# A change to a kernel

A Trainium2 kernel in raw Bass. Each change is traced through the code before it is run; then its result is given, and at the end why.

## The inputs

From the reference program:

~~~python
kernel_name = 'mk_cond_seq_d4_seqx_r8_96ba7b'
~~~

The reference program's inputs, by name, type and shape:

~~~text
x: float32 [16, 128, 128]
itok_B_0_7: int32 [16]
itok_B_6_14: int32 [16]
condB_theta: float32 [16]
condB_phi: float32 [16]
itok_B_0_15: int32 [16]
L0_cond_Wi: float32 [8, 128, 512]
L0_cond_bi: float32 [8, 512]
L0_cond_Wo: float32 [8, 512, 128]
L0_cond_bo: float32 [8, 128]
L0_cond_gamma: float32 [8, 128]
L0_cond_beta: float32 [8, 128]
L1_cond_ln_g: float32 [128]
L1_cond_ln_b: float32 [128]
L1_cond_subj_emb: float32 [32, 64]
L1_cond_hyp_w1: float32 [64, 128]
L1_cond_hyp_b1: float32 [128]
L1_cond_hyp_w2: float32 [128, 128]
L1_cond_hyp_b2: float32 [128]
L1_cond_sty_w1: float32 [128, 64]
L1_cond_sty_b1: float32 [64]
L1_cond_sty_w2: float32 [64, 256]
L1_cond_sty_b2: float32 [256]
L1_cond_router_w: float32 [128, 8]
L1_cond_exp_w1: float32 [8, 128, 512]
L1_cond_exp_b1: float32 [8, 512]
L1_cond_exp_w2: float32 [8, 512, 128]
L1_cond_exp_b2: float32 [8, 128]
L3_cond_down_W: float32 [32, 128]
L3_cond_down_b: float32 [32]
L3_cond_up_W: float32 [128, 32]
L3_cond_up_b: float32 [128]
L3_cond_expert_W: float32 [16, 32, 32]
L3_cond_expert_b: float32 [16, 32]
L3_cond_domain_emb: float32 [16, 32]
L3_cond_ln_gamma: float32 [128]
L3_cond_ln_beta: float32 [128]
~~~

## The kernel

This version passes the check below. Parts that the changes do not touch are left out, as marked.

~~~python
from contextlib import ExitStack
import concourse.bass as bass
from concourse import mybir
F32 = mybir.dt.float32
BF16 = mybir.dt.bfloat16
I32 = mybir.dt.int32
U32 = mybir.dt.uint32
ALU = mybir.AluOpType
ACT = mybir.ActivationFunctionType
AX = mybir.AxisListType
P = 128
ROUND = 12582912.0
TWO_PI_HI = 6.28125
# ... lines 14 to 32 stand in the diff
    NG = NB // GS
    GW = GS * D
    TOPK = 2
    NROW = NB * S
    BLOCKS = (TOPK * NROW + E1 * (P - 1)) // P
# ... lines 38 to 41 left out
    y_dram = nc.dram_tensor("expert_rows", (TOPK * NROW, D), F32, kind="Internal").ap()
    with ExitStack() as ctx:
        def sb(name, shape, dt=F32):
            return ctx.enter_context(nc.sbuf_tensor(name, shape, dt))
        def sem(name):
            return ctx.enter_context(nc.semaphore(name))
        bank = [ctx.enter_context(nc.psum_tensor(f"bank{i}", [P, 512], F32)) for i in range(8)]
        ident = sb("ident", [P, P])
        upper = sb("upper", [P, P], BF16)
        ones_bf = sb("ones_bf", [P, P], BF16)
        ones_row = sb("ones_row", [1, NB])
# ... lines 53 to 59 left out
        ids = sb("ids", [NS, 3, NB], I32)
# ... lines 61 to 63 left out
        valid = sb("valid", [NS, NB])
        invalid = sb("invalid", [NS, NB])
# ... lines 66 to 88 stand in the diff
        hyp_d = sb("hyp_d", [SM, NB])
# ... lines 90 to 93 left out
        g_pos = sb("g_pos", [P, NB])
# ... lines 95 to 101 stand in the diff
        wi = w0_place[:, 0].rearrange("p (s f) -> p s f", s=4)
        wo = w0_place[:, 1].rearrange("p (s c d) -> p s c d", s=4, c=FC)
        tab0 = sb("tab0", [P, 3, E0, D])
        act0 = sb("act0", [P, 2, FC, P])
        x_bo = sb("x_bo", [P, 2, GS, D])
        r0 = sb("r0", [P, 2, GS, D])
        z0 = sb("z0", [P, 2, GS, D])
        zg = sb("zg", [P, 2, GS, D])
# ... lines 110 to 116 left out
        hT = sb("hT", [P, 2, GW])
# ... lines 118 to 152 left out
        b2_tab = sb("b2_tab", [P, E1, D])
        got = sb("got", [P, 4, D])
        gotT = sb("gotT", [P, 2, P])
# ... lines 156 to 183 stand in the diff
        st3 = sb("st3", [P, GS, 6])
# ... lines 185 to 197 stand in the diff
        l_y = [sem(f"l_y{g}") for g in range(NG)]
        k_pool = sem("k_pool")
        k_dve = sem("k_dve")
        v_ids = sem("v_ids")
        p_pro = sem("p_pro")
        v_pro = sem("v_pro")
# ... lines 204 to 207 left out
        v_rot = sem("v_rot")
        vc = sem("vc")
# ... lines 210 to 239 left out
        v_gate = sem("v_gate")
        gat = [sem(f"gat{i}") for i in range(4)]
        sca = [sem(f"sca{i}") for i in range(4)]
# ... lines 243 to 246 left out
        a_hid = sem("a_hid")
# ... lines 248 to 261 stand in the diff
        g_o3 = sem("g_o3")
        s_out = [sem(f"s_out{i}") for i in range(2)]
        class Chain:
            def __init__(self, eng, s):
                self.eng, self.s, self.n = eng, s, 0
            def do(self, ins):
                self.n += 1
                return ins.then_inc(self.s, 1)
# ... lines 270 to 293 stand in the diff
                    sp.wait_ge(p_down, b - 3)
                sp.dma_start(wi[:, b % 4, :], l0_wi[bass.ds(e, 1)].rearrange("o h i -> h (o i)"))\
# ... lines 296 to 307 stand in the diff
                    sp.dma_start(w2[:, i], exp_w2[i].rearrange("(c p) d -> p c d", p=P)).then_inc(l_w1, 16)
            sp.dma_start(b2_tab[:], exp_b2.rearrange("(o e) d -> o e d", o=1).to_broadcast([P, E1, D]))\
                .then_inc(l_w1, 16)
            sp.wait_ge(v_ids, 1)
# ... lines 312 to 325 stand in the diff
                    .then_inc(s_out[g % 2], 16)
            for i in range(2):
                sp.wait_ge(s_out[i], 16 * NG // 2)
        @block.gpsimd
# ... lines 330 to 336 stand in the diff
            pool.wait_ge(k_pool, 4)
            g_.affine_select(out=ident[:], in_=ident[:], compare_op=ALU.not_equal, fill=1.0, base=0,
# ... lines 339 to 357 stand in the diff
                pool.wait_ge(l_x[g], 16)
                if g >= 2:
                    pool.wait_ge(v_r0, g - 1)
                for k in range(GS):
# ... lines 362 to 365 left out
                    last.then_inc(g_xbo, 1)
# ... lines 367 to 402 left out
            def scatter(n):
                pool.wait_ge(v_y, n + 1)
                g_.indirect_dma_start(y_dram, bass.IndirectOffsetOnAxis(ap=dest_i[:, n:n + 1], axis=0),
                                      y_blk[:, n % 4, :], None,
                                      bounds_check=TOPK * NROW - 1, oob_is_err=False)\
                    .then_inc(sca[n % 4], 16)
            for n in range(3):
                gather(n)
            for n in range(BLOCKS + LAG):
                if n + 3 < BLOCKS:
# ... lines 413 to 430 stand in the diff
            def shift3(g):
                pool.wait_ge(v_zg3, g + 1)
# ... lines 433 to 447 stand in the diff
            def store_rows(g):
# ... lines 449 to 451 left out
                a_.activation(h_row[:, g % 2], bank[7][:], ACT.Copy).then_inc(a_hrow, 1)
# ... lines 453 to 481 stand in the diff
                if b >= 2:
                    act.wait_ge(p_down, b - 1)
                for c in range(FC):
                    last = a_.activation(act0[:, b % 2, c, :], bank[1 + b % 2][:, c * P:(c + 1) * P], ACT.Gelu,
                                         bias=cols[:, bass.ds(e * FC + (R_BI + c), 1)])
                last.then_inc(a_gelu, 1)
# ... lines 488 to 493 left out
            for i in range(4):
                act.wait_ge(p_m3, i + 1)
                a_.activation(m3[0:A, GS * i:GS * (i + 1), :], bank[1 + i][0:A, :], ACT.Copy).then_inc(a_m3, 1)
            for n in range(BLOCKS):
# ... lines 498 to 503 left out
                for c in range(FC):
# ... lines 505 to 520 stand in the diff
            def mm(out_, lhsT, rhs, start=True, stop=True):
                return t_.matmul(out_, lhsT, rhs, start=start, stop=stop)
            def x_transposes(g):
                pe.wait_ge(l_x[g], 16)
                if g >= 1:
                    pe.wait_ge(v_xT, g)
                for k in range(GS):
# ... lines 528 to 553 stand in the diff
                if b >= 2:
                    pe.wait_ge(a_gelu, b - 1)
                for c in range(FC):
                    last = mm(bank[1 + b % 2][:, c * P:(c + 1) * P], wi[:, b % 4, c * P:(c + 1) * P],
                              xT[:, (b // GS) % 2, (b % GS) * P:(b % GS + 1) * P])
                last.then_inc(p_up, 1)
            def down(b):
                g, k = divmod(b, GS)
                pe.wait_ge(a_gelu, b + 1)
                if k == 0 and g >= 2:
                    pe.wait_ge(v_r0, g - 1)
                for c in range(FC):
                    last = mm(bank[3 + g % 2][:, k * P:(k + 1) * P], act0[:, b % 2, c, :], wo[:, b % 4, c, :],
                              start=(c == 0), stop=(c == FC - 1))
                last.then_inc(p_down, 1)
            def z_transposes(g):
                pe.wait_ge(v_z1, GS * (g + 1))
# ... lines 571 to 577 stand in the diff
            def route(g):
                pe.wait_ge(v_hT, g + 1)
                if g >= 1:
# ... lines 581 to 589 stand in the diff
            for b in range(NB):
                if b % GS == 2 and b // GS + 1 < NG:
# ... lines 592 to 597 left out
                if b % GS == 1 and b >= 2 * GS + 1:
# ... lines 599 to 608 stand in the diff
            mm(bank[6][:, 128:256], upper[:], both[:].rearrange("p e t -> p (e t)"))
            mm(bank[6][:, 256:384], ones_bf[:], both[:].rearrange("p e t -> p (e t)")).then_inc(p_rank, 1)
# ... lines 611 to 621 stand in the diff
                last = mm(bank[5][:, 0:2 * BLOCKS], hot_in[:, j, :],
                          hot_blk[:, j].rearrange("p a n -> p (a n)"), start=(j == 0), stop=(j == KT - 1))
            last.then_inc(p_inv, 1)
            pe.wait_ge(a_m3, 4)
            pe.wait_ge(v_idx, 1)
            pe.wait_ge(a_hrow, NG)
            pe.wait_ge(l_w1, 16 * (2 * E1 + 1))
# ... lines 629 to 642 left out
            def blk_down(n, e):
# ... lines 644 to 650 left out
                last.then_inc(p_y, 1)
            rows_T(0)
            for n in range(BLOCKS + LAG):
# ... lines 654 to 657 left out
                if n + 1 < BLOCKS:
                    rows_T(n + 1)
# ... lines 660 to 692 stand in the diff
            ch = Chain(dve, vc)
            do, settle = ch.do, ch.settle
            dve.wait_ge(k_pool, 4)
# ... lines 696 to 702 stand in the diff
            do(v_.tensor_scalar(id3_clip[:], ids_f[:, 2, :], 0.0, float(E3 - 1), ALU.max, ALU.min))
            do(v_.tensor_scalar(invalid[:], ids_f[:, 2, :], 0.0, None, ALU.is_ge))
            do(v_.tensor_scalar(pick_subj[:], ids_f[:, 1, :], part_f[0:NS, 0:1], None, ALU.is_equal))
# ... lines 706 to 708 left out
            do(v_.tensor_scalar(pick_l3[:], id3_clip[0:E3, :], part_f[0:E3, 0:1], None, ALU.is_equal))
            do(v_.scalar_tensor_tensor(out=valid[:], in0=ids_f[:, 2, :], scalar=float(E3), in1=invalid[:],
# ... lines 711 to 719 stand in the diff
            do(v_.tensor_scalar(turns[:], turns[:], -ROUND, None, ALU.add))
# ... lines 721 to 727 left out
            v_.tensor_scalar(arg[:], arg[:], PI, -PI, ALU.min, ALU.max).then_inc(v_arg, 1)
            def evac_xT(g):
                dve.wait_ge(p_xT, g + 1)
# ... lines 731 to 750 stand in the diff
            v_.scalar_tensor_tensor(out=g_abs[:], in0=g_pre[:], scalar=-1.0, in1=g_pre[:],
# ... lines 752 to 772 stand in the diff
                    do(v_.bn_stats(st[:, kind, k, :], src(k)))
# ... lines 774 to 777 left out
            def l0_sum(g):
                dve.wait_ge(p_down, GS * (g + 1))
                dve.wait_ge(g_xbo, GS * (g + 1))
                v_.tensor_tensor(r0[:, g % 2].rearrange("p k d -> p (k d)"), bank[3 + g % 2][:],
                                 x_bo[:, g % 2].rearrange("p k d -> p (k d)"), ALU.add).then_inc(v_r0, 1)
# ... lines 783 to 863 left out
            l1_norm(NG - 1)
            top2(NG - 2)
# ... lines 866 to 878 stand in the diff
            flat = lambda t: t[:].rearrange("p e t -> p (e t)")
            do(v_.tensor_copy(flat(tot), bank[6][:, 256:384]))
# ... lines 881 to 950 left out
            def gate_values():
# ... lines 952 to 963 left out
                for c in range(TOPK):
                    last = v_.tensor_tensor(gates[:, c, :], soft[:, :, c], soft_s[:, 3, :], ALU.mult)
# ... lines 966 to 971 stand in the diff
                    dve.wait_ge(p_u, n - 1)
                v_.tensor_copy(gotT[:, n % 2, :], bank[6 + n % 2][:, 0:P]).then_inc(v_gT, 1)
# ... lines 974 to 986 left out
            for n in range(BLOCKS + LAG):
# ... lines 988 to 992 left out
                if n >= LAG:
                    m = n - LAG
                    dve.wait_ge(p_y, m + 1)
                    if m >= 4:
                        dve.wait_ge(sca[m % 4], 16 * (m // 4))
# ... lines 998 to 1010 stand in the diff
                                               scalar=gates[:, 0, t:t + 1], in1=x1[:, t, :],
# ... lines 1012 to 1089 stand in the diff
~~~

## The check

Each version is built for the chip and then run in the instruction-level simulator with its race detector on. The run must end, and the outputs must be finite and agree with the reference within bounds. A version can fail by a data race, a semaphore race, a deadlock, NaN or inf, wrong values, a read of memory that it has not written, or a refusal by the build. The simulator fills memory that was never written with NaN and refuses most reads of bytes that still belong to an earlier tile.

## Change 1, to the kernel above

~~~diff
--- before.py
+++ after.py
@@ -14,19 +14,22 @@
 TWO_PI_LO = 0.0019353071795864769
 PI = 3.1415925
 FAR = 1.0e6
-def conditional_layers_kernel(nc, x, id_l0, id_l1, theta, phi, id_l3,
-                              l0_wi, l0_bi, l0_wo, l0_bo, l0_gamma, l0_beta,
-                              ln_g, ln_b, subj_emb, hyp_w1, hyp_b1, hyp_w2, hyp_b2,
-                              sty_w1, sty_b1, sty_w2, sty_b2, router_w,
-                              exp_w1, exp_b1, exp_w2, exp_b2,
-                              down_w, down_b, up_w, up_b, l3_w, l3_b, l3_emb, l3_gamma, l3_beta,
-                              out):
+def small_layout(sizes):
+    at, cols = {}, 0
+    for name, width in sizes:
+        at[name] = (cols, width)
+        cols += width
+    return at, cols
+SMALL = (("angle", 16), ("sign", 1), ("l0_bi", 32), ("exp_b1", 32), ("hyp_b1", 1), ("hyp_b2", 1), ("sty_b1", 1),
+         ("sty_b2", 2), ("ln_g", 1), ("ln_b", 1), ("down_b", 1), ("emb", 64), ("hyp_w1", 128),
+         ("hyp_w2", 128), ("sty_w1", 64), ("sty_w2", 256), ("router_w", 8),
+         ("down_T", 32), ("down_T_swapped", 32), ("up_T", 128), ("l3_b", 32), ("l3_emb", 32))
+def conditional_layers_kernel(nc, x, ids3, l0_wi, l0_wo, l0_rows, small_in, exp_w1, exp_w2, exp_b2,
+                              l3_w, l3_rows, out):
     NB, S, D = x.shape
     E0, _, FF = l0_wi.shape
     E1 = exp_w1.shape[0]
-    NS, SE = subj_emb.shape
-    SH = hyp_w1.shape[1]
-    SM = sty_w1.shape[1]
+    NS, SE, SH, SM = 32, 64, 128, 64
     E3, A, _ = l3_w.shape
     FC = FF // P
     GS = 4
@@ -66,23 +69,26 @@
         pick_subj = sb("pick_subj", [NS, NB])
         pick_l3 = sb("pick_l3", [E3, NB])
         pick_l3_valid = sb("pick_l3_valid", [E3, NB])
+        at, small_cols = small_layout(SMALL)
+        assert small_cols == small_in.shape[1]
+        small = sb("small", [P, small_cols])
+        col = {name: first for name, (first, _) in at.items()}
+        part = lambda name, rows: small[0:rows, at[name][0]:at[name][0] + at[name][1]]
+        cols = small
         R_BI, R_B1, R_H1, R_H2, R_S1, R_S2, R_LG, R_LB, R_DB = (
-            0, E0 * FC, E0 * FC + E1 * FC, E0 * FC + E1 * FC + 1, E0 * FC + E1 * FC + 2,
-            E0 * FC + E1 * FC + 3, E0 * FC + E1 * FC + 5, E0 * FC + E1 * FC + 6, E0 * FC + E1 * FC + 7)
-        NR = R_DB + 1
-        rows = sb("rows", [NR, P])
-        cols = sb("cols", [P, NR])
-        angle = sb("angle", [P, 2, NB])
-        arg = sb("arg", [P, 4, NB])
-        turns = sb("turns", [P, 4, NB])
-        trig = sb("trig", [P, 4, NB])
-        rot_same = sb("rot_same", [P, NB, 4])
-        rot_swap = sb("rot_swap", [P, NB, 4])
-        emb_sb = sb("emb_sb", [NS, SE])
-        hw1 = sb("hw1", [SE, SH])
-        hw2 = sb("hw2", [SH, SH])
-        sw1 = sb("sw1", [SH, SM])
-        sw2 = sb("sw2", [SM, 2 * D])
+            col[n] for n in ("l0_bi", "exp_b1", "hyp_b1", "hyp_b2", "sty_b1", "sty_b2", "ln_g", "ln_b", "down_b"))
+        S_SIGN = col["sign"]
+        angle = part("angle", P)
+        arg = sb("arg", [P, 2, NB])
+        turns = sb("turns", [P, 2, NB])
+        trig = sb("trig", [P, 2, NB])
+        rot_same = sb("rot_same", [P, NB])
+        rot_swap = sb("rot_swap", [P, NB])
+        emb_sb = part("emb", NS)
+        hw1 = part("hyp_w1", SE)
+        hw2 = part("hyp_w2", SH)
+        sw1 = part("sty_w1", SH)
+        sw2 = part("sty_w2", SM)
         hyp_a = sb("hyp_a", [SE, NB])
         hyp_b = sb("hyp_b", [SH, NB])
         hyp_c = sb("hyp_c", [SH, NB])
@@ -95,7 +101,7 @@
         film_g = sb("film_g", [P, NB])
         film_b = sb("film_b", [P, NB])
         g_sq = sb("g_sq", [P, 1])
-        rw = sb("rw", [P, E1])
+        rw = part("router_w", P)
         x_sb = sb("x_sb", [P, NB, D])
         xT = sb("xT", [P, 2, GW])
         w0_place = sb("w0_place", [P, 2, 4 * FF])
@@ -156,28 +162,26 @@
         w1_now = sb("w1_now", [P, 2, FF])
         hid = sb("hid", [P, 2, FC, P])
         y_blk = sb("y_blk", [P, 4, D])
-        dw = sb("dw", [A, D])
-        dwT = sb("dwT", [P, A])
-        uw = sb("uw", [P, A])
-        uwT = sb("uwT", [A, D])
-        ub = sb("ub", [1, D])
+        dwT = part("down_T", P)
+        dwT_sw = part("down_T_swapped", P)
+        uwT = part("up_T", A)
         w3 = sb("w3", [A, NB, A])
         w3v = sb("w3v", [A, NB, A])
         eye3 = sb("eye3", [A, NB, A])
-        b3 = sb("b3", [E3, A])
-        e3 = sb("e3", [E3, A])
+        b3 = part("l3_b", E3)
+        e3 = part("l3_emb", E3)
         c3 = sb("c3", [A, NB])
         bias3 = sb("bias3", [NB, D])
         m3 = sb("m3", [A + 1, NB, D])
-        g3 = sb("g3", [P, D])
-        be3 = sb("be3", [P, D])
+        rows3 = sb("rows3", [P, 3, D])
+        g3, be3, ub = rows3[:, 0, :], rows3[:, 1, :], rows3[0:1, 2, :]
         assert NG * TOPK * GS * D == 2 * 4 * FF
         y_in = w0_place[:].rearrange("p a f -> p (a f)").rearrange("p (g k t d) -> p g k t d", g=NG, k=TOPK, t=GS)
-        u_a, u_b, t_same, t_swap = x_bo, z0, zg, r0
-        xr = sb("xr", [P, 2, GS, D])
-        xrT = xT
+        u_a, u_b, uT, rot = x_bo, z0, xT, x_sb
+        rot_diag = sb("rot_diag", [P, D])
+        dw_rot = sb("dw_rot", [P, NB, A])
+        dw_tmp = sb("dw_tmp", [P, NB, A])
         a3 = sb("a3", [A + 1, 2, GW])
-        r3 = sb("r3", [P, 2, GS, D])
         z3 = sb("z3", [P, 2, GS, D])
         zg3 = sb("zg3", [P, 2, GS, D])
         o3 = sb("o3", [P, 2, GS, D])
@@ -185,13 +189,13 @@
         mv3 = sb("mv3", [P, 2, GS, 2])
         ve3 = sb("ve3", [P, 2, GS])
         rs3 = sb("rs3", [P, 2, GS])
+        nmr3 = sb("nmr3", [P, 2, GS])
         l_ids = sem("l_ids")
         l_x = [sem(f"l_x{g}") for g in range(NG)]
         l_w0 = [sem(f"l_w0_{s}") for s in range(4)]
         l_tab0 = sem("l_tab0")
-        l_rows = sem("l_rows")
         l_small = sem("l_small")
-        l_ang = sem("l_ang")
+        l_rows3 = sem("l_rows3")
         l_w1 = sem("l_w1")
         l_w3 = sem("l_w3")
         l_m3 = sem("l_m3")
@@ -248,14 +252,14 @@
         p_y = sem("p_y")
         v_y = sem("v_y")
         v_u3 = sem("v_u3")
-        g_swap = sem("g_swap")
-        v_xr = sem("v_xr")
-        p_xrT = sem("p_xrT")
-        a_xrT = sem("a_xrT")
+        p_uT = sem("p_uT")
+        a_uT = sem("a_uT")
         p_dn3 = sem("p_dn3")
         a_gelu3 = sem("a_gelu3")
+        p_res3 = sem("p_res3")
         p_up3 = sem("p_up3")
-        v_r3 = sem("v_r3")
+        v_nmr3 = sem("v_nmr3")
+        a_z3 = sem("a_z3")
         v_var3 = sem("v_var3")
         g_rstd3 = sem("g_rstd3")
         v_zg3 = sem("v_zg3")
@@ -270,24 +274,17 @@
             def settle(self):
                 self.eng.wait_ge(self.s, self.n)
         block = ctx.enter_context(nc.Block())
+        y_v = y_dram.rearrange("(k t p) d -> p k t d", k=TOPK, p=P)
         row = lambda ap: ap.rearrange("(o n) -> o n", o=1)
         pro = bank[7]
-        c0 = NR
+        c0 = 0
         q_se, q_h1, q_h2, q_s1, q_ga, q_be = (pro[:, c0 + NB * i:c0 + NB * (i + 1)] for i in range(6))
-        q_dwT = bank[5][:, 0:A]
-        q_c3 = bank[5][:, A:A + NB]
-        q_uwT = bank[5][:, A + NB:A + NB + D]
+        q_c3 = bank[5][:, 0:NB]
         q_bias3 = bank[0][0:NB, 0:D]
         @block.sync
         def _(sp):
-            sp.dma_start(ids[:, 0, :], row(id_l0).to_broadcast([NS, NB])).then_inc(l_ids, 16)
-            sp.dma_start(ids[:, 1, :], row(id_l1).to_broadcast([NS, NB])).then_inc(l_ids, 16)
-            sp.dma_start(ids[:, 2, :], row(id_l3).to_broadcast([NS, NB])).then_inc(l_ids, 16)
-            def load_x(g):
-                sp.dma_start(x_sb[:, GS * g:GS * (g + 1), :],
-                             x[GS * g:GS * (g + 1)].rearrange("b s d -> s b d")).then_inc(l_x[g], 16)
-            load_x(0)
-            sp.wait_ge(l_ids, 48)
+            sp.dma_start(ids[:].rearrange("p k b -> p (k b)"), row(ids3).to_broadcast([NS, 3 * NB])).then_inc(l_ids, 16)
+            sp.wait_ge(l_ids, 16)
             for b in range(NB):
                 e = sp.value_load(ids[0:1, 0, b:b + 1], min_val=0, max_val=E0 - 1)
                 if b >= 4:
@@ -296,12 +293,6 @@
                     .then_inc(l_w0[b % 4], 16)
                 sp.dma_start(wo[:, b % 4, :, :], l0_wo[bass.ds(e, 1)].rearrange("o (c p) h -> p (o c) h", p=P))\
                     .then_inc(l_w0[b % 4], 16)
-                if b < NG - 1:
-                    load_x(b + 1)
-                if b == 0:
-                    for i, t in enumerate((l0_bo, l0_gamma, l0_beta)):
-                        sp.dma_start(tab0[:, i], t.rearrange("(o e) d -> o e d", o=1).to_broadcast([P, E0, D]))\
-                            .then_inc(l_tab0, 16)
                 if b >= NB - E1:
                     i = b - (NB - E1)
                     sp.dma_start(w1[:, i, :], exp_w1[i]).then_inc(l_w1, 16)
@@ -312,14 +303,12 @@
             for b in range(NB):
                 e = sp.value_load(id3_clip_i[0:1, b:b + 1], min_val=0, max_val=E3 - 1)
                 sp.dma_start(w3[:, b, :], l3_w[bass.ds(e, 1)].rearrange("o p a -> p (o a)")).then_inc(l_w3, 16)
-            sp.wait_ge(v_pro, 10)
+            sp.wait_ge(v_pro, 7)
             sp.dma_start(m3[A:A + 1, :, :], bias3[:]).then_inc(l_m3, 16)
             for i in range(4):
                 sp.wait_ge(sca[i], 16 * len(range(i, BLOCKS, 4)))
-            y_v = y_dram.rearrange("(k t p) d -> p k t d", k=TOPK, p=P)
             for g in range(NG):
-                for k in range(TOPK):
-                    sp.dma_start(y_in[:, g, k], y_v[:, k, GS * g:GS * (g + 1), :]).then_inc(l_y[g], 16)
+                sp.dma_start(y_in[:, g, 0], y_v[:, 0, GS * g:GS * (g + 1), :]).then_inc(l_y[g], 16)
             for g in range(NG):
                 sp.wait_ge(g_o3, g + 1)
                 sp.dma_start(out[GS * g:GS * (g + 1)].rearrange("b s d -> s b d"), o3[:, g % 2])\
@@ -330,7 +319,7 @@
         def _(pool):
             g_ = nc.gpsimd
             ch = Chain(pool, gc)
-            g_.memset(rows[:], 0.0).then_inc(k_pool, 1)
+            g_.memset(ones_row[:], 1.0).then_inc(k_pool, 1)
             g_.memset(ident[:], 0.0).then_inc(k_pool, 1)
             g_.iota(col_i[:], [[1, P]], base=0, channel_multiplier=0).then_inc(k_pool, 1)
             g_.iota(part_i[:], [[0, 1]], base=0, channel_multiplier=1).then_inc(k_pool, 1)
@@ -339,19 +328,18 @@
                              pattern=[[-1, P]], channel_multiplier=1).then_inc(k_pool, 1)
             g_.memset(minus_half[:], -0.5).then_inc(k_pool, 1)
             g_.memset(ones_bf[:], 1.0).then_inc(k_pool, 1)
-            g_.memset(ones_row[:], 1.0).then_inc(k_pool, 1)
             g_.memset(scan_mask[:], 1.0).then_inc(k_pool, 1)
             g_.memset(a3[:], 1.0).then_inc(k_pool, 1)
-            pool.wait_ge(k_pool, 10)
+            pool.wait_ge(k_pool, 9)
             g_.affine_select(out=upper[:], in_=ones_bf[:], compare_op=ALU.is_gt, fill=0.0, base=0,
                              pattern=[[1, P]], channel_multiplier=-1).then_inc(k_pool, 1)
             g_.memset(scan_mask[:, :, 0:1], 0.0).then_inc(k_pool, 1)
             g_.memset(eye3[:], 0.0).then_inc(k_pool, 1)
-            pool.wait_ge(k_pool, 13)
+            pool.wait_ge(k_pool, 12)
             g_.affine_select(out=eye3[:], in_=eye3[:], compare_op=ALU.not_equal, fill=1.0, base=0,
                              pattern=[[0, NB], [-1, A]], channel_multiplier=1).then_inc(k_pool, 1)
-            pool.wait_ge(l_ids, 48)
-            pool.wait_ge(l_tab0, 48)
+            pool.wait_ge(l_ids, 16)
+            pool.wait_ge(l_tab0, 16)
             def expert_row(b):
                 return pool.value_load(ids[0:1, 0, b:b + 1], min_val=0, max_val=E0 - 1)
             def add_bo(g):
@@ -413,18 +401,7 @@
                     gather(n + 3)
                 if n >= LAG:
                     scatter(n - LAG)
-            pool.wait_ge(v_rot, 1)
-            def swap(g):
-                for k in range(GS):
-                    b = GS * g + k
-                    pool.wait_ge(v_u3, b + 1)
-                    if g >= 2:
-                        pool.wait_ge(v_xr, g - 1)
-                    g_.tensor_tensor(t_swap[:, g % 2, k, :].rearrange("p (q j) -> p q j", j=4),
-                                     u_b[:, g % 2, k, :].rearrange("p (q j) -> p q j", j=4),
-                                     rot_swap[:, b:b + 1, :].to_broadcast([P, D // 4, 4]), ALU.mult)\
-                        .then_inc(g_swap, 1)
-            def norm3(g):
+            def power3(g):
                 pool.wait_ge(v_var3, g + 1)
                 g_.tensor_tensor(rs3[:, g % 2, :], ve3[:, g % 2, :], minus_half[:, 0:GS], ALU.pow)\
                     .then_inc(g_rstd3, 1)
@@ -433,15 +410,14 @@
                 if g >= 2:
                     pool.wait_ge(s_out[g % 2], 16 * (g // 2))
                 g_.tensor_tensor(o3[:, g % 2], zg3[:, g % 2],
-                                 be3[:].rearrange("p (o d) -> p o d", o=1).to_broadcast([P, GS, D]), ALU.add)\
+                                 be3.rearrange("p (o d) -> p o d", o=1).to_broadcast([P, GS, D]), ALU.add)\
                     .then_inc(g_o3, 1)
-            pool.wait_ge(l_small, 16 * 13)
-            for g in range(NG + 1):
-                if g < NG:
-                    swap(g)
-                if g >= 1:
-                    norm3(g - 1)
-                    shift3(g - 1)
+            pool.wait_ge(l_rows3, 16)
+            power3(0)
+            for g in range(NG):
+                if g + 1 < NG:
+                    power3(g + 1)
+                shift3(g)
         @block.scalar
         def _(act):
             a_ = nc.scalar
@@ -453,29 +429,24 @@
                 act.wait_ge(a_hrow, g + 1)
                 act.dma_start(h_dram.rearrange("(t p) d -> p t d", p=P)[:, GS * g:GS * (g + 1), :], h_row[:, g % 2])\
                     .then_inc(st_h[g % 2], 16)
-            act.dma_start(angle[:, 0, :], row(theta).to_broadcast([P, NB])).then_inc(l_ang, 16)
-            act.dma_start(angle[:, 1, :], row(phi).to_broadcast([P, NB])).then_inc(l_ang, 16)
-            act.wait_ge(k_pool, 1)
-            for at, v, n in ((R_BI, l0_bi.rearrange("e (c p) -> (e c) p", p=P), E0 * FC),
-                             (R_B1, exp_b1.rearrange("e (c p) -> (e c) p", p=P), E1 * FC),
-                             (R_S2, sty_b2.rearrange("(c p) -> c p", p=P), 2)):
-                act.dma_start(rows[at:at + n, :], v).then_inc(l_rows, 16)
-            for at, v, n in ((R_H1, hyp_b1, SH), (R_H2, hyp_b2, SH), (R_S1, sty_b1, SM),
-                             (R_LG, ln_g, D), (R_LB, ln_b, D), (R_DB, down_b, A)):
-                act.dma_start(rows[at:at + 1, 0:n], row(v)).then_inc(l_rows, 16)
-            for dst, src in ((emb_sb[:], subj_emb), (hw1[:], hyp_w1), (hw2[:], hyp_w2), (sw1[:], sty_w1),
-                             (sw2[:], sty_w2), (rw[:], router_w), (dw[:], down_w), (uw[:], up_w),
-                             (ub[:], row(up_b)), (b3[:], l3_b), (e3[:], l3_emb),
-                             (g3[:], row(l3_gamma).to_broadcast([P, D])),
-                             (be3[:], row(l3_beta).to_broadcast([P, D]))):
-                act.dma_start(dst, src).then_inc(l_small, 16)
+            def load_x(g):
+                act.dma_start(x_sb[:, GS * g:GS * (g + 1), :],
+                              x[GS * g:GS * (g + 1)].rearrange("b s d -> s b d")).then_inc(l_x[g], 16)
+            load_x(0)
+            act.dma_start(small[:], small_in).then_inc(l_small, 16)
+            act.dma_start(tab0[:].rearrange("p i e d -> p (i e d)"),
+                          row(l0_rows.rearrange("i e d -> (i e d)")).to_broadcast([P, 3 * E0 * D])).then_inc(l_tab0, 16)
+            for g in range(1, NG):
+                load_x(g)
+            act.dma_start(rows3[:].rearrange("p i d -> p (i d)"),
+                          row(l3_rows.rearrange("i d -> (i d)")).to_broadcast([P, 3 * D])).then_inc(l_rows3, 16)
             act.wait_ge(v_arg, 1)
             a_.activation(trig[:], arg[:], ACT.Sin).then_inc(a_trig, 1)
             act.wait_ge(v_soft_in, 1)
             a_.activation(g_exp[:], g_abs[:], ACT.Exp, scale=-1.0).then_inc(ac, 1)
             act.wait_ge(ac, 1)
             a_.activation(g_ln[:], g_exp[:], ACT.Ln, bias=1.0).then_inc(a_soft, 1)
-            act.wait_ge(v_pro, 1)
+            act.wait_ge(l_ids, 16)
             for b in range(NB):
                 e = act.value_load(ids[0:1, 0, b:b + 1], min_val=0, max_val=E0 - 1)
                 act.wait_ge(p_up, b + 1)
@@ -505,16 +476,36 @@
                     last = a_.activation(hid[:, n % 2, c, :], bank[n % 2][:, c * P:(c + 1) * P], ACT.Relu,
                                          bias=cols[:, bass.ds(e * FC + (R_B1 + c), 1)])
                 last.then_inc(a_hid, 1)
+            for i in range(4):
+                act.wait_ge(sca[i], 16 * len(range(i, BLOCKS, 4)))
             for g in range(NG):
-                act.wait_ge(p_xrT, g + 1)
-                if g >= 2:
-                    act.wait_ge(p_dn3, g - 1)
-                a_.activation(xrT[:, g % 2, :], bank[0 + g % 2][:], ACT.Copy).then_inc(a_xrT, 1)
+                act.dma_start(y_in[:, g, 1], y_v[:, 1, GS * g:GS * (g + 1), :]).then_inc(l_y[g], 16)
+            def evac_uT(g):
+                act.wait_ge(p_uT, g + 1)
+                if g >= 2:
+                    act.wait_ge(p_res3, g - 1)
+                a_.activation(uT[:, g % 2, :], bank[g % 2][:], ACT.Copy).then_inc(a_uT, 1)
+            def gelu3(g):
                 act.wait_ge(p_dn3, g + 1)
                 if g >= 2:
                     act.wait_ge(p_up3, g - 1)
                 a_.activation(a3[0:A, g % 2, :], bank[2 + g % 2][0:A, :], ACT.Gelu,
                               bias=cols[0:A, R_DB:R_DB + 1]).then_inc(a_gelu3, 1)
+            def norm3(g):
+                act.wait_ge(v_nmr3, g + 1)
+                if g >= 2:
+                    act.wait_ge(v_zg3, g - 1)
+                for k in range(GS):
+                    last = a_.activation(z3[:, g % 2, k, :], bank[4 + g][:, k * P:(k + 1) * P], ACT.Identity,
+                                         bias=nmr3[:, g % 2, k:k + 1], scale=rs3[:, g % 2, k:k + 1])
+                last.then_inc(a_z3, 1)
+            evac_uT(0)
+            gelu3(0)
+            for g in range(1, NG):
+                evac_uT(g)
+                gelu3(g)
+                norm3(g - 1)
+            norm3(NG - 1)
         @block.tensor
         def _(pe):
             t_ = nc.tensor
@@ -528,26 +519,21 @@
                     last = t_.transpose(bank[0][:, k * P:(k + 1) * P], x_sb[:, GS * g + k, :], ident[:])
                 last.then_inc(p_xT, 1)
             pe.wait_ge(k_pool, 5)
-            pe.wait_ge(l_rows, 16 * 9)
-            t_.transpose(pro[:, 0:NR], rows[:], ident[0:NR, 0:NR]).then_inc(p_pro, 1)
             x_transposes(0)
-            pe.wait_ge(l_small, 16 * 13)
+            pe.wait_ge(l_small, 16)
             pe.wait_ge(v_ids, 1)
+            mm(q_se[0:SE], emb_sb, pick_subj[:]).then_inc(p_pro, 1)
             pe.wait_ge(v_pro, 1)
-            mm(q_se[0:SE], emb_sb[:], pick_subj[:]).then_inc(p_pro, 1)
+            mm(q_h1[0:SH], hw1, hyp_a[:]).then_inc(p_pro, 1)
             pe.wait_ge(v_pro, 2)
-            mm(q_h1[0:SH], hw1[:], hyp_a[:]).then_inc(p_pro, 1)
+            mm(q_h2[0:SH], hw2, hyp_b[:]).then_inc(p_pro, 1)
             pe.wait_ge(v_pro, 3)
-            mm(q_h2[0:SH], hw2[:], hyp_b[:]).then_inc(p_pro, 1)
+            mm(q_s1[0:SM], sw1, hyp_c[:]).then_inc(p_pro, 1)
             pe.wait_ge(v_pro, 4)
-            mm(q_s1[0:SM], sw1[:], hyp_c[:]).then_inc(p_pro, 1)
-            pe.wait_ge(v_pro, 5)
             mm(q_ga, sw2[:, 0:D], hyp_d[:])
             mm(q_be, sw2[:, D:2 * D], hyp_d[:]).then_inc(p_pro, 1)
-            t_.transpose(q_dwT, dw[:], ident[0:A, 0:A])
-            t_.transpose(q_uwT[0:A], uw[:], ident[:])
-            mm(q_c3[0:A], b3[:], pick_l3_valid[:], stop=False)
-            mm(q_c3[0:A], e3[:], pick_l3[:], start=False).then_inc(p_pro, 1)
+            mm(q_c3[0:A], b3, pick_l3_valid[:], stop=False)
+            mm(q_c3[0:A], e3, pick_l3[:], start=False).then_inc(p_pro, 1)
             def up(b):
                 pe.wait_ge(v_xT, b // GS + 1)
                 pe.wait_ge(l_w0[b % 4], 32 * (b // 4 + 1))
@@ -571,7 +557,7 @@
                 if g >= 1:
                     pe.wait_ge(v_hT, g)
                 else:
-                    pe.wait_ge(v_pro, 9)
+                    pe.wait_ge(v_pro, 6)
                 for k in range(GS):
                     last = t_.transpose(bank[5][:, k * P:(k + 1) * P], z1[:, g % 2, k, :], ident[:])
                 last.then_inc(p_zT, 1)
@@ -581,9 +567,9 @@
                     pe.wait_ge(a_hrow, g)
                     pe.wait_ge(v_top, g)
                 else:
-                    pe.wait_ge(v_pro, 9)
-                for k in range(GS):
-                    mm(bank[6][:, k * E1:(k + 1) * E1], hT[:, g % 2, k * P:(k + 1) * P], rw[:])
+                    pe.wait_ge(v_pro, 6)
+                for k in range(GS):
+                    mm(bank[6][:, k * E1:(k + 1) * E1], hT[:, g % 2, k * P:(k + 1) * P], rw)
                 for k in range(GS):
                     last = t_.transpose(bank[7][:, k * P:(k + 1) * P], hT[:, g % 2, k * P:(k + 1) * P], ident[:])
                 last.then_inc(p_rt, 1)
@@ -599,10 +585,11 @@
                     route(b // GS - 2)
             down(NB - 1)
             route(NG - 2)
-            pe.wait_ge(v_pro, 9)
+            pe.wait_ge(v_pro, 6)
             pe.wait_ge(v_xT, NG)
-            mm(q_bias3, c3[:], uwT[:], stop=False)
-            mm(q_bias3, ones_row[:], ub[:], start=False).then_inc(p_pro, 1)
+            pe.wait_ge(l_rows3, 16)
+            mm(q_bias3, c3[:], uwT, stop=False)
+            mm(q_bias3, ones_row[:], ub, start=False).then_inc(p_pro, 1)
             z_transposes(NG - 1)
             route(NG - 1)
             pe.wait_ge(v_top, NG)
@@ -611,11 +598,11 @@
             pe.wait_ge(v_w3, 1)
             pe.wait_ge(v_r0, NG)
             for b in range(NB):
-                last = mm(bank[1 + b // GS][0:A, (b % GS) * D:(b % GS + 1) * D], w3v[:, b, :], uwT[:])
+                last = mm(bank[1 + b // GS][0:A, (b % GS) * D:(b % GS + 1) * D], w3v[:, b, :], uwT)
                 if b % GS == GS - 1:
                     last.then_inc(p_m3, 1)
             pe.wait_ge(v_hot, 1)
-            pe.wait_ge(v_pro, 10)
+            pe.wait_ge(v_pro, 7)
             for j in range(KT):
                 if j % 8 == 0 and j:
                     pe.wait_ge(v_hot, j // 8 + 1)
@@ -660,33 +647,41 @@
                 if n >= LAG:
                     blk_down(n - LAG, e)
             def l3_T(g):
-                pe.wait_ge(v_xr, g + 1)
-                if g >= 2:
-                    pe.wait_ge(a_xrT, g - 1)
-                for k in range(GS):
-                    last = t_.transpose(bank[g % 2][:, k * P:(k + 1) * P], xr[:, g % 2, k, :], ident[:])
-                last.then_inc(p_xrT, 1)
+                pe.wait_ge(v_u3, GS * (g + 1))
+                if g >= 2:
+                    pe.wait_ge(a_uT, g - 1)
+                for k in range(GS):
+                    last = t_.transpose(bank[g % 2][:, k * P:(k + 1) * P], u_b[:, g % 2, k, :], ident[:])
+                last.then_inc(p_uT, 1)
             def l3_down(g):
-                pe.wait_ge(a_xrT, g + 1)
+                pe.wait_ge(a_uT, g + 1)
                 if g >= 2:
                     pe.wait_ge(a_gelu3, g - 1)
-                mm(bank[2 + g % 2][0:A, :], dwT[:], xrT[:, g % 2, :]).then_inc(p_dn3, 1)
+                for k in range(GS):
+                    last = mm(bank[2 + g % 2][0:A, k * P:(k + 1) * P], dw_rot[:, GS * g + k, :],
+                              uT[:, g % 2, k * P:(k + 1) * P])
+                last.then_inc(p_dn3, 1)
             def l3_up(g):
+                for k in range(GS):
+                    ks = slice(k * P, (k + 1) * P)
+                    last = mm(bank[4 + g][:, ks], uT[:, g % 2, ks], rot[:, GS * g + k, :],
+                              start=(k == 0), stop=False)
+                last.then_inc(p_res3, 1)
                 pe.wait_ge(a_gelu3, g + 1)
-                if g >= 2:
-                    pe.wait_ge(v_r3, g - 1)
-                for k in range(GS):
-                    last = mm(bank[4 + g % 2][:, k * P:(k + 1) * P], a3[:, g % 2, k * P:(k + 1) * P],
-                              m3[:, GS * g + k, :])
+                for k in range(GS):
+                    ks = slice(k * P, (k + 1) * P)
+                    last = mm(bank[4 + g][:, ks], a3[:, g % 2, ks], m3[:, GS * g + k, :], start=False,
+                              stop=(k == GS - 1))
                 last.then_inc(p_up3, 1)
             pe.wait_ge(l_m3, 16)
             pe.wait_ge(v_y, BLOCKS)
-            for g in range(NG + 1):
-                if g < NG:
-                    l3_T(g)
-                    l3_down(g)
-                if g >= 1:
-                    l3_up(g - 1)
+            pe.wait_ge(v_rot, 1)
+            l3_T(0)
+            for g in range(NG):
+                l3_down(g)
+                l3_up(g)
+                if g + 1 < NG:
+                    l3_T(g + 1)
         @block.vector
         def _(dve):
             v_ = nc.vector
@@ -696,7 +691,7 @@
             v_.tensor_copy(col_f[:], col_i[:]).then_inc(k_dve, 1)
             v_.tensor_copy(col_bf[:], col_i[:]).then_inc(k_dve, 1)
             v_.tensor_copy(part_f[:], part_i[:]).then_inc(k_dve, 1)
-            dve.wait_ge(l_ids, 48)
+            dve.wait_ge(l_ids, 16)
             do(v_.tensor_copy(ids_f[:], ids[:]))
             settle()
             dve.wait_ge(k_dve, 3)
@@ -711,9 +706,9 @@
                                        op0=ALU.is_lt, op1=ALU.mult))
             settle()
             v_.tensor_scalar(invalid[:], valid[:], -1.0, 1.0, ALU.mult, ALU.add).then_inc(v_ids, 1)
-            dve.wait_ge(l_ang, 32)
-            do(v_.tensor_copy(arg[:, 0:4:2, :], angle[:]))
-            do(v_.tensor_scalar(arg[:, 1:4:2, :], angle[:], 1.5707963267948966, None, ALU.add))
+            dve.wait_ge(l_small, 16)
+            do(v_.tensor_copy(arg[:, 0, :], angle))
+            do(v_.tensor_scalar(arg[:, 1, :], angle, 1.5707963267948966, None, ALU.add))
             settle()
             do(v_.tensor_scalar(turns[:], arg[:], 0.15915494309189535, ROUND, ALU.mult, ALU.add))
             settle()
@@ -731,20 +726,17 @@
                 if g >= 2:
                     dve.wait_ge(p_up, GS * (g - 1))
                 v_.tensor_copy(xT[:, g % 2, :], bank[0][:]).then_inc(v_xT, 1)
+            evac_xT(0)
             dve.wait_ge(p_pro, 1)
-            v_.tensor_copy(cols[:], pro[:, 0:NR]).then_inc(v_pro, 1)
-            evac_xT(0)
+            v_.tensor_copy(hyp_a[:], q_se[0:SE]).then_inc(v_pro, 1)
             dve.wait_ge(p_pro, 2)
-            v_.tensor_copy(hyp_a[:], q_se[0:SE]).then_inc(v_pro, 1)
+            v_.tensor_scalar(hyp_b[:], q_h1, cols[:, R_H1:R_H1 + 1], 0.0, ALU.add, ALU.max).then_inc(v_pro, 1)
             dve.wait_ge(p_pro, 3)
-            dve.wait_ge(v_pro, 2)
-            v_.tensor_scalar(hyp_b[:], q_h1, cols[:, R_H1:R_H1 + 1], 0.0, ALU.add, ALU.max).then_inc(v_pro, 1)
+            v_.tensor_scalar(hyp_c[:], q_h2, cols[:, R_H2:R_H2 + 1], None, ALU.add).then_inc(v_pro, 1)
             dve.wait_ge(p_pro, 4)
-            v_.tensor_scalar(hyp_c[:], q_h2, cols[:, R_H2:R_H2 + 1], None, ALU.add).then_inc(v_pro, 1)
-            dve.wait_ge(p_pro, 5)
             v_.tensor_scalar(hyp_d[:], q_s1[0:SM], cols[0:SM, R_S1:R_S1 + 1], 0.0, ALU.add, ALU.max)\
                 .then_inc(v_pro, 1)
-            dve.wait_ge(p_pro, 6)
+            dve.wait_ge(p_pro, 5)
             do(v_.tensor_scalar(g_pre[:], q_ga, cols[:, R_S2:R_S2 + 1], None, ALU.add))
             v_.tensor_scalar(film_b[:], q_be, cols[:, R_S2 + 1:R_S2 + 2], None, ALU.add).then_inc(v_pro, 1)
             settle()
@@ -752,21 +744,14 @@
                                     op0=ALU.mult, op1=ALU.max).then_inc(v_soft_in, 1)
             do(v_.tensor_scalar(g_pos[:], g_pre[:], 0.0, 1e-8, ALU.max, ALU.add))
             do(v_.tensor_tensor(g_sq[:], cols[:, R_LG:R_LG + 1], cols[:, R_LG:R_LG + 1], ALU.mult))
-            dve.wait_ge(p_pro, 7)
-            v_.tensor_copy(dwT[:], q_dwT).then_inc(v_pro, 1)
-            v_.tensor_copy(uwT[:], q_uwT[0:A]).then_inc(v_pro, 1)
+            dve.wait_ge(p_pro, 6)
             v_.tensor_copy(c3[:], q_c3[0:A]).then_inc(v_pro, 1)
             settle()
             dve.wait_ge(a_soft, 1)
             do(v_.tensor_tensor(film_g[:], g_pos[:], g_ln[:], ALU.add))
             dve.wait_ge(a_trig, 1)
-            for j in range(4):
-                do(v_.tensor_copy(rot_same[:, :, j], trig[:, 2 * (j // 2) + 1, :]))
-                last = v_.tensor_scalar(rot_swap[:, :, j], trig[:, 2 * (j // 2), :], 1.0 if j % 2 else -1.0,
-                                        None, ALU.mult)
-                if j < 3:
-                    do(last)
-            last.then_inc(v_rot, 1)
+            do(v_.tensor_copy(rot_same[:], trig[:, 1, :]))
+            do(v_.tensor_scalar(rot_swap[:], trig[:, 0, :], small[:, S_SIGN:S_SIGN + 1], None, ALU.mult))
             settle()
             def stats(kind, src):
                 for k in range(GS):
@@ -866,13 +851,13 @@
             row_stats(NG - 1)
             film_h(NG - 1)
             dve.wait_ge(l_w3, 16 * NB)
-            dve.wait_ge(k_pool, 14)
+            dve.wait_ge(k_pool, 13)
             over_a = lambda v: v[0:A, :].rearrange("p (b o) -> p b o", o=1).to_broadcast([A, NB, A])
             do(v_.tensor_tensor(w3v[:], w3[:], over_a(valid), ALU.mult))
             do(v_.tensor_tensor(eye3[:], eye3[:], over_a(invalid), ALU.mult))
             settle()
             v_.tensor_tensor(w3v[:], w3v[:], eye3[:], ALU.add).then_inc(v_w3, 1)
-            dve.wait_ge(p_pro, 8)
+            dve.wait_ge(p_pro, 7)
             v_.tensor_copy(bias3[:], q_bias3).then_inc(v_pro, 1)
             top2(NG - 1)
             dve.wait_ge(p_rank, 1)
@@ -966,6 +951,27 @@
                     if c == 0:
                         do(last)
                 last.then_inc(v_gate, 1)
+            swapped = lambda ap: ap.rearrange("p (q j) -> p q j", j=2)[:, :, ::-1]
+            paired = lambda ap: ap.rearrange("p (q j) -> p q j", j=2)
+            def rotation(b):
+                settle()
+                do(v_.tensor_scalar(rot_diag[:], ident[:], rot_same[:, b:b + 1], None, ALU.mult))
+                settle()
+                last = v_.scalar_tensor_tensor(out=paired(rot[:, b, :]), in0=swapped(ident[:]),
+                                               scalar=rot_swap[:, b:b + 1], in1=paired(rot_diag[:]),
+                                               op0=ALU.mult, op1=ALU.add)
+                if b == NB - 1:
+                    last.then_inc(v_rot, 1)
+                else:
+                    do(last)
+            def down_rotated():
+                over_b = lambda t: t.rearrange("p (o a) -> p o a", o=1).to_broadcast([P, NB, A])
+                over_a_ = lambda t: t[:].rearrange("p (b o) -> p b o", o=1).to_broadcast([P, NB, A])
+                do(v_.tensor_tensor(dw_rot[:], over_b(dwT), over_a_(rot_same), ALU.mult))
+                do(v_.tensor_tensor(dw_tmp[:], over_b(dwT_sw), over_a_(rot_swap), ALU.mult))
+                settle()
+                do(v_.tensor_tensor(dw_rot[:], dw_rot[:], dw_tmp[:], ALU.add))
+                settle()
             def rows_T(n):
                 dve.wait_ge(p_gT, n + 1)
                 if n >= 2:
@@ -998,13 +1004,14 @@
                     v_.tensor_tensor(y_blk[:, m % 4, :], bank[4 + m % 2][:, 0:D],
                                      b2_tab[:, bass.ds(ex.pop(m), 1), :].rearrange("p o d -> p (o d)"), ALU.add)\
                         .then_inc(v_y, 1)
-                if n == 4:
+                if n == 2:
                     gate_values()
+                if n == 3:
+                    down_rotated()
+                if 4 <= n < 4 + NB:
+                    rotation(n - 4)
             def combine(g):
                 dve.wait_ge(l_y[g], 32)
-                if g == 0:
-                    dve.wait_ge(v_gate, 1)
-                    dve.wait_ge(v_rot, 1)
                 for k in range(GS):
                     t = GS * g + k
                     do(v_.scalar_tensor_tensor(out=u_a[:, g % 2, k, :], in0=y_in[:, g, 0, k, :],
@@ -1012,78 +1019,92 @@
                                                op0=ALU.mult, op1=ALU.add))
                 settle()
                 if g >= 2:
-                    dve.wait_ge(g_swap, GS * (g - 1))
+                    dve.wait_ge(p_uT, g - 1)
                 for k in range(GS):
                     t = GS * g + k
                     v_.scalar_tensor_tensor(out=u_b[:, g % 2, k, :], in0=y_in[:, g, 1, k, :],
                                             scalar=gates[:, 1, t:t + 1], in1=u_a[:, g % 2, k, :],
                                             op0=ALU.mult, op1=ALU.add).then_inc(v_u3, 1)
-            def rotate(g):
-                for k in range(GS):
-                    t = GS * g + k
-                    dve.wait_ge(v_u3, t + 1)
-                    do(v_.tensor_tensor(t_same[:, g % 2, k, :].rearrange("p (q j) -> p q j", j=4),
-                                        u_b[:, g % 2, k, :].rearrange("p (q j) -> p q j", j=4),
-                                        rot_same[:, t:t + 1, :].to_broadcast([P, D // 4, 4]), ALU.mult))
-                settle()
-                dve.wait_ge(g_swap, GS * (g + 1))
-                if g >= 2:
-                    dve.wait_ge(p_xrT, g - 1)
-                pairs = lambda t: t[:, g % 2].rearrange("p k (q j) -> p (k q) j", j=2)
-                v_.tensor_tensor(pairs(xr), pairs(t_same), pairs(t_swap)[:, :, ::-1], ALU.add).then_inc(v_xr, 1)
-            def l3_sum(g):
+            def stats3(g):
                 dve.wait_ge(p_up3, g + 1)
-                dve.wait_ge(v_xr, g + 1)
-                fl = lambda t: t[:, g % 2].rearrange("p k d -> p (k d)")
-                v_.tensor_tensor(fl(r3), bank[4 + g % 2][:], fl(xr), ALU.add).then_inc(v_r3, 1)
-                dve.wait_ge(v_r3, g + 1)
-                for k in range(GS):
-                    do(v_.bn_stats(st3[:, k, :], r3[:, g % 2, k, :]))
+                for k in range(GS):
+                    do(v_.bn_stats(st3[:, k, :], bank[4 + g][:, k * P:(k + 1) * P]))
                 settle()
                 for k in range(GS):
                     do(v_.bn_aggr(mv3[:, g % 2, k, :], st3[:, k, :]))
                 settle()
                 v_.tensor_scalar(ve3[:, g % 2, :], mv3[:, g % 2, :, 1], 1e-5, None, ALU.add).then_inc(v_var3, 1)
-            def l3_norm(g):
+            def shift_of_norm3(g):
                 dve.wait_ge(g_rstd3, g + 1)
                 if g >= 2:
+                    dve.wait_ge(a_z3, g - 1)
+                v_.scalar_tensor_tensor(out=nmr3[:, g % 2, :], in0=mv3[:, g % 2, :, 0], scalar=-1.0,
+                                        in1=rs3[:, g % 2, :], op0=ALU.mult, op1=ALU.mult).then_inc(v_nmr3, 1)
+            def scale3(g):
+                dve.wait_ge(a_z3, g + 1)
+                if g >= 2:
                     dve.wait_ge(g_o3, g - 1)
-                for k in range(GS):
-                    do(v_.tensor_scalar(z3[:, g % 2, k, :], r3[:, g % 2, k, :], mv3[:, g % 2, k, 0:1],
-                                        rs3[:, g % 2, k:k + 1], ALU.subtract, ALU.mult))
-                settle()
                 v_.tensor_tensor(zg3[:, g % 2], z3[:, g % 2],
-                                 g3[:].rearrange("p (o d) -> p o d", o=1).to_broadcast([P, GS, D]), ALU.mult)\
+                                 g3.rearrange("p (o d) -> p o d", o=1).to_broadcast([P, GS, D]), ALU.mult)\
                     .then_inc(v_zg3, 1)
+            dve.wait_ge(l_rows3, 16)
+            dve.wait_ge(v_gate, 1)
             combine(0)
-            rotate(0)
-            for g in range(NG):
-                if g + 1 < NG:
-                    combine(g + 1)
-                    rotate(g + 1)
-                l3_sum(g)
-                l3_norm(g)
-_INS = ['x', 'itok_B_0_7', 'itok_B_6_14', 'condB_theta', 'condB_phi', 'itok_B_0_15',
-        'L0_cond_Wi', 'L0_cond_bi', 'L0_cond_Wo', 'L0_cond_bo', 'L0_cond_gamma', 'L0_cond_beta',
-        'L1_cond_ln_g', 'L1_cond_ln_b', 'L1_cond_subj_emb', 'L1_cond_hyp_w1', 'L1_cond_hyp_b1',
-        'L1_cond_hyp_w2', 'L1_cond_hyp_b2', 'L1_cond_sty_w1', 'L1_cond_sty_b1', 'L1_cond_sty_w2',
-        'L1_cond_sty_b2', 'L1_cond_router_w', 'L1_cond_exp_w1', 'L1_cond_exp_b1', 'L1_cond_exp_w2',
-        'L1_cond_exp_b2', 'L3_cond_down_W', 'L3_cond_down_b', 'L3_cond_up_W', 'L3_cond_up_b',
-        'L3_cond_expert_W', 'L3_cond_expert_b', 'L3_cond_domain_emb', 'L3_cond_ln_gamma',
-        'L3_cond_ln_beta']
+            combine(1)
+            combine(2)
+            stats3(0)
+            shift_of_norm3(0)
+            combine(3)
+            for g in range(1, NG):
+                stats3(g)
+                shift_of_norm3(g)
+                scale3(g - 1)
+            scale3(NG - 1)
 def kernel(**inputs):
     import numpy as _np
     import concourse.bacc as _bacc
     from concourse import mybir as _mybir
     from concourse.bass_utils import run_bass_kernel_spmd as _run
+    a = {name: _np.asarray(v) for name, v in inputs.items()}
+    nb, _, d = a["x"].shape
+    def columns(v):
+        v = v.reshape(-1, min(v.shape[-1], P))
+        return _np.pad(v.T, ((0, P - v.shape[1]), (0, 0)))
+    def down(m):
+        return _np.pad(m, ((0, P - m.shape[0]), (0, 0)))
+    th, ph = a["condB_theta"], a["condB_phi"]
+    down_t = a["L3_cond_down_W"].T
+    swapped = down_t.reshape(d // 2, 2, -1)[:, ::-1].reshape(d, -1)
+    small = _np.concatenate([
+        _np.tile(_np.stack([th, th, ph, ph]), (d // 4, 1)),
+        _np.tile(_np.array([[-1.0], [1.0]], _np.float32), (d // 2, 1)),
+        columns(a["L0_cond_bi"]), columns(a["L1_cond_exp_b1"]), columns(a["L1_cond_hyp_b1"]),
+        columns(a["L1_cond_hyp_b2"]), columns(a["L1_cond_sty_b1"]), columns(a["L1_cond_sty_b2"]),
+        columns(a["L1_cond_ln_g"]), columns(a["L1_cond_ln_b"]), columns(a["L3_cond_down_b"]),
+        down(a["L1_cond_subj_emb"]), down(a["L1_cond_hyp_w1"]), down(a["L1_cond_hyp_w2"]),
+        down(a["L1_cond_sty_w1"]), down(a["L1_cond_sty_w2"]), down(a["L1_cond_router_w"]),
+        down_t, swapped, down(a["L3_cond_up_W"].T), down(a["L3_cond_expert_b"]), down(a["L3_cond_domain_emb"]),
+    ], axis=1)
+    laid_out = [
+        ("x", a["x"]),
+        ("ids3", _np.concatenate([a["itok_B_0_7"], a["itok_B_6_14"], a["itok_B_0_15"]])),
+        ("l0_wi", a["L0_cond_Wi"]),
+        ("l0_wo", a["L0_cond_Wo"]),
+        ("l0_rows", _np.stack([a["L0_cond_bo"], a["L0_cond_gamma"], a["L0_cond_beta"]])),
+        ("small", small),
+        ("exp_w1", a["L1_cond_exp_w1"]),
+        ("exp_w2", a["L1_cond_exp_w2"]),
+        ("exp_b2", a["L1_cond_exp_b2"]),
+        ("l3_w", a["L3_cond_expert_W"]),
+        ("l3_rows", _np.stack([a["L3_cond_ln_gamma"], a["L3_cond_ln_beta"], a["L3_cond_up_b"]])),
+    ]
     nc = _bacc.Bacc("TRN2", target_bir_lowering=False, num_devices=1)
     arrays, args = {}, []
-    for name in _INS:
-        a = _np.ascontiguousarray(inputs[name])
-        arrays[f"in_{name}_dram"] = a
-        args.append(nc.dram_tensor(f"in_{name}_dram", a.shape, _mybir.dt.from_np(a.dtype), kind="ExternalInput").ap())
-    shape = tuple(inputs['x'].shape)
-    args.append(nc.dram_tensor("out_dram", shape, _mybir.dt.float32, kind="ExternalOutput").ap())
+    for name, v in laid_out:
+        v = _np.ascontiguousarray(v)
+        arrays[f"in_{name}"] = v
+        args.append(nc.dram_tensor(f"in_{name}", v.shape, _mybir.dt.from_np(v.dtype), kind="ExternalInput").ap())
+    args.append(nc.dram_tensor("out_dram", a["x"].shape, _mybir.dt.float32, kind="ExternalOutput").ap())
     conditional_layers_kernel(nc, *args)
     r = _run(nc, [arrays], core_ids=[0])
     return r.results[0]["out_dram"]
~~~

### Trace

1. Hunks in order.
- Signature, `small_layout`, `SMALL`: eleven packed inputs; NS, SE, SH, SM become 32, 64, 128, 64.
- `small` replaces `rows`, `cols`, `angle` and the small weights; trig buffers shrink to [P,2,NB].
- `rw`, `dwT`, `dwT_sw`, `uwT`, `b3`, `e3` become views of `small`; `rows3` holds g3, be3, ub. uT aliases xT, rot aliases x_sb; new `rot_diag`, `dw_rot`, `dw_tmp`, `nmr3`; xr and r3 go.
- Semaphores: l_rows and l_ang go; l_rows3, p_uT, a_uT, p_res3, v_nmr3, a_z3 arrive.
- SP: one ids load; x and tab0 loads leave; `y_in[:, g, 0]` only.
- Pool: k_pool renumbered; swap removed; power3/shift3.
- ACT: loads, `y_in[:, g, 1]`, evac_uT, gelu3, norm3.
- PE: prologue renumbered; l3 uses bank 4+g.
- DVE: prologue, rotation, down_rotated, combine, stats3, shift_of_norm3, scale3.
- Host packing.

2. Does the host layout equal `SMALL`? The concatenate order is angle, sign, l0_bi, exp_b1, hyp_b1, hyp_b2, sty_b1, sty_b2, ln_g, ln_b, down_b, emb, hyp_w1, hyp_w2, sty_w1, sty_w2, router_w, down_T, swapped, up_T, l3_b, l3_emb: the same names in the same order. Widths sum to 993 columns, 3972 B per partition. `columns` of a [E,512] bias reshapes to (e c) rows and transposes, the old `(e c) p` order. A 64-wide bias is padded to 128 rows. ids order 0_7, 6_14, 0_15 matches the old id_l0, id_l1, id_l3. xr and r3 alone freed 8192 B, and the old small tensors went too; added are 3972 + 512 + 4096 + 1536 B and little else, so space does not bind.

3. k_pool: ones_row, ident, two iotas make 4; ident select 5; minus_half, ones_bf, scan_mask, a3 make 9, and `pool.wait_ge(k_pool, 9)`. upper, scan_mask column, eye3 memset make 12, waited; the eye3 select makes 13, and DVE waits 13. Counts agree.

4. Prologue. p_pro: se 1, h1 2, h2 3, s1 4, ga/be 5, c3 6, bias3 7. v_pro: hyp_a 1, hyp_b 2, hyp_c 3, hyp_d 4, film_b 5, c3 6, bias3 7. PE waits v_pro 1, 2, 3, 4 between its products, so bank 7 is not written while DVE reads it. z_transposes(0) and route(0) wait 6, which follows the reads of banks 5 and 7. SP waits 7 for bias3. DVE runs evac_xT(0) before p_pro 1, and PE issues x_transposes(0) before it: no cycle.

5. Who orders reads of `small`? PE waits `l_small, 16`; DVE waits it before angle. ACT waits no l_small, yet reads cols as a GELU bias. Is that a race? ACT has passed `act.wait_ge(v_arg, 1)`, which DVE raises after its l_small wait. Closed. Its value_load has its own l_ids wait. rows3 is awaited by PE, Pool and DVE. tab0 is one DMA and Pool waits 16; other tab0 readers are in lines left out.

6. Rotation algebra. Product is uT.T @ rot, with rot[p,p] = cos and rot[p,p^1] = rot_swap[p]. Output column 0 is u0·cos + u1·rot_swap[1], sign +1; column 1 is u1·cos − u0·sin. The old swapped add gave the same. Angles th, th, ph, ph repeat by p mod 4, matching `2 * (j // 2)`. dw_rot[d] = cos·dwT[d] + rot_swap[d]·dwT[d^1], the same matrix folded into the down weights. Values agree.

7. rot overwrites x_sb during block iterations n = 4..19. BLOCKS = (4096 + 1016)//128 = 39, so all 16 are built. Are old reads done? DVE waited p_xT through NG in evac_xT and `g_xbo, GS * (g + 1)` in l0_sum, so the PE transposes and Pool additions are finished. rot_diag is reused only after settle(); the rot write follows a settle as well. down_rotated at n = 3 settles, and the final rotation raises v_rot, which PE waits before l3_T. Closed for every visible reader. Negative inner step on ident uses the free dimension only.

8. gate_values moves from n = 4 to n = 2. Its body is partly left out; visible results gates and v_gate are only used by combine, after `dve.wait_ge(v_gate, 1)`. Nothing printed makes it wait on later work.

9. y_in halves: SP adds 16, ACT adds 16, DVE waits 32. Can another mix give 32? Each semaphore receives exactly two increments of 16, so 32 needs both full completions, as the Trainium skill's DMA page requires. ACT waits all four sca counts; those scatters follow v_y and PE's earlier use of w0_place. ACT has issued every hid block first, so the wait can be met.

10. uT over xT: ACT passed `p_up, b + 1` for all b, so layer-0 reads are done. For g = 2, evac_uT waits p_res3 1; l3_down(0) precedes that residual, and the Trainium skill's tensor page gives matmuls in-order completion. u_b slot 0 at combine(2) waits p_uT 1. Both reuses are covered.

11. PSUM flags in l3_up: k = 0 has start=True, k = 1..3 start=False, then four a3 products start=False. Is the first write to columns 128..511 an addition onto stale data? By the Trainium skill's PSUM page, the first flagged matmul clears the bits of the whole bank over the written quadrants; M = 128 covers all four. So k = 1..3 overwrite, and a3 adds. Only one group is open per bank. Banks 4..7: PE waited v_y BLOCKS, gotT was evacuated before use (v_gT), bank 7 was covered by a_hrow. Each bank then serves one g. DVE stats3 precedes ACT norm3 through v_nmr3, so they do not collide.

12. Tail by hand. PE: T0, down0, up0, T1. DVE: combine 0,1,2 (p_uT 1), stats3(0), shift(0), combine 3 (p_uT 2), stats3(1), shift(1), scale3(0). ACT: evac0, gelu0, evac1, gelu1, norm0, evac2 and on. Pool: power0, power1, shift3(0), power2. scale3(0) needs a_z3 1 from norm0, which needs only nmr3 of g = 0. power2 needs v_var3 3, and DVE reaches it after scale3(0), which frees Pool's shift3(0). The last trip: power3(3) follows shift3(1), fed by scale3(1), before stats3(3). No cycle.

13. rs3 slot 0 rewritten by power3(2) while norm3(0) reads it? v_var3 3 comes after scale3(0)'s `a_z3, 1`. mv3 and ve3 are likewise behind shift(0). nmr3 waits a_z3, z3 waits v_zg3, zg3 waits g_o3, o3 waits s_out. Closed.

14. Operand legality: ACT reads PSUM with [P,1] bias and scale; bn_stats reads one PSUM input; Pool touches SBUF only; no DMA touches PSUM.

15. No fault survives. Riskiest new access is rot written into x_sb, closed by `dve.wait_ge(g_xbo, GS * (g + 1))` with the p_xT waits; next is bank 4+g accumulation, closed by start on k = 0. Residual doubt lies in left-out lines. The forecast is a pass.

Verdict before the run: it passes the check (chance of passing: 82 in 100).

### Result

The version passed the check.

## Why change 1 passed

A near version failed with a data race:

~~~text
RaceCondition: Single-core race (core 0)
WRITE(rot_diag) without proper synchronization with prior op READ(rot_diag) which is DVE instruction #365, but this WRITE is only synchronized with DVE instructions through #364.
[cut]
~~~

From that version to this one:

~~~diff
--- before.py
+++ after.py
@@ -665,10 +665,12 @@
                 for k in range(GS):
                     ks = slice(k * P, (k + 1) * P)
-                    last = mm(bank[4 + g][:, ks], uT[:, g % 2, ks], rot[:, GS * g + k, :], stop=False)
+                    last = mm(bank[4 + g][:, ks], uT[:, g % 2, ks], rot[:, GS * g + k, :],
+                              start=(k == 0), stop=False)
                 last.then_inc(p_res3, 1)
                 pe.wait_ge(a_gelu3, g + 1)
                 for k in range(GS):
                     ks = slice(k * P, (k + 1) * P)
-                    last = mm(bank[4 + g][:, ks], a3[:, g % 2, ks], m3[:, GS * g + k, :], start=False)
+                    last = mm(bank[4 + g][:, ks], a3[:, g % 2, ks], m3[:, GS * g + k, :], start=False,
+                              stop=(k == GS - 1))
                 last.then_inc(p_up3, 1)
             pe.wait_ge(l_m3, 16)
@@ -953,4 +955,5 @@
             paired = lambda ap: ap.rearrange("p (q j) -> p q j", j=2)
             def rotation(b):
+                settle()
                 do(v_.tensor_scalar(rot_diag[:], ident[:], rot_same[:, b:b + 1], None, ALU.mult))
                 settle()
~~~

The easiest place to break was the single scratch tile `rot_diag`, rewritten on every call of `rotation(b)`. Its last reader, `scalar_tensor_tensor` with `in1=paired(rot_diag[:])`, is counted on the chain by `do(last)`. The next call opens with `settle()`, which waits on that count before `tensor_scalar` overwrites the tile.

The near version lacked that opening `settle()`. Its message says the WRITE of `rot_diag` was ordered after DVE instructions only through #364, while the READ is #365. Those words fit the previous block's read: the `settle()` inside the body covers the earlier `tensor_scalar` but not the read after it. The deciding rule comes from the message: the checker wants a wait or an explicit drain even between two instructions of the Vector engine, when the later one overwrites what the earlier one reads.

The near version also differs in `start` of the residual products and in `stop` of the a3 products. There, if `start` defaults to True as in the `mm` helper, each of the four k clears the bank's bits, so only k = 3 would still accumulate the a3 product, by the Trainium skill's PSUM page. Its message does not reach that; not run. In the passing version `start=(k == 0)` clears once, k = 1 to 3 overwrite, and the a3 products add.

On a chip. No chip run of this version is shown, and a pass in the simulator leaves that open.

The trace in hindsight. Step 7 decided it: "rot_diag is reused only after settle()" is the line the near version lacked. Step 11 closed the accumulation flags.

Step 2's "xr and r3 alone freed 8192 B" holds for the two together: each is [P, 2, GS, D] fp32, 2·4·128·4 = 4096 B. Its 993 columns recount: 16+1+32+32+1+1+1+2+1+1+1 = 89, +64+128+128+64+256+8 = 737, +32+32+128+32+32 = 993.

Step 8 rested on left-out lines of `gate_values`; step 5 on left-out tab0 readers; step 11 on left-out evacuations. The pass settles those for the simulator only.

To carry over. When one scratch tile is rewritten per call on the Vector engine, check that a wait or an explicit drain covers the previous call's last read, not only the write in between; and when several accumulation groups are open at once in one PSUM bank and quadrant, check that no product issued there after the first carries `start`.
